# A change to a kernel

A Trainium2 kernel in raw Bass. Each change is traced through the code before it is run; then its result is given, and at the end why.

## The inputs

From the reference program:

~~~python
kernel_name = 'mk_adj_resnorm_d1_adj_r2_edb933'
_drawn_inputs = setup_inputs
def setup_inputs(seed: int=0):
    np.random.seed(seed)
    _w = jnp.asarray
    def _rec_inputs():
        import jax
        import jax.numpy as jnp
        _gk = jax.random.key(seed)
        x = 7.22e-05 + 1 * jax.random.normal(jax.random.fold_in(_gk, 1), (32, 256, 512), jnp.float32)
        _w = (1.0 + jnp.arange(256, dtype=jnp.float32)) ** (-0.5)
        _w = _w / _w.mean()
        _pij = jnp.clip(0.015625 * _w[:, None] * _w[None, :], 0.0, 1.0)
        _a = jax.random.uniform(jax.random.fold_in(_gk, 2), (256, 256)) < _pij
        _a = jnp.logical_or(_a, jnp.eye(256, dtype=bool))
        _af = _a.astype(jnp.float32)
        adj = _af
        return (x, adj)
    x, adj = _rec_inputs()
    def _L0_gnn_setup():
        import jax, jax.numpy as jnp
        import numpy as np
        EPS = 1e-08
        def _row_stochastic_causal(A, causal_mask):
            A = A * causal_mask
            deg = jnp.maximum(A.sum(axis=-1, keepdims=True), EPS)
            return A / deg
        key = jax.random.key(seed)
        k = jax.random.split(key, 5)
        B, N, D = (4, 1024, 512)
        s = 1.0 / np.sqrt(D)
        h = jax.random.normal(k[0], (B, N, D), dtype=jnp.float32)
        W_lang = jax.random.normal(k[1], (D, D), dtype=jnp.float32) * s
        W_grav = jax.random.normal(k[2], (D, D), dtype=jnp.float32) * s
        W_V = jax.random.normal(k[3], (D, D), dtype=jnp.float32) * s
        W_O = jax.random.normal(k[4], (D, D), dtype=jnp.float32) * s
        causal_mask = jnp.tril(jnp.ones((N, N), dtype=jnp.float32))
        gate_logit = jnp.zeros((), jnp.float32)
        log_sigma = jnp.zeros((), jnp.float32)
        return {'h': h, 'causal_mask': causal_mask, 'W_lang': W_lang, 'W_grav': W_grav, 'W_V': W_V, 'W_O': W_O, 'gate_logit': gate_logit, 'log_sigma': log_sigma}
    _L0_gnn_all = _L0_gnn_setup()
    _L0_gnn_in = {k: v for k, v in _L0_gnn_all.items() if k in ('W_lang', 'W_grav', 'W_V', 'W_O', 'gate_logit', 'log_sigma')}
    del _L0_gnn_all
    return {'x': x, 'adj': adj, 'L0_gnn_W_lang': _L0_gnn_in['W_lang'], 'L0_gnn_W_grav': _L0_gnn_in['W_grav'], 'L0_gnn_W_V': _L0_gnn_in['W_V'], 'L0_gnn_W_O': _L0_gnn_in['W_O'], 'L0_gnn_gate_logit': _L0_gnn_in['gate_logit'], 'L0_gnn_log_sigma': _L0_gnn_in['log_sigma']}
def setup_inputs(seed=0):
    import zlib
    import numpy as np
    out = dict(_drawn_inputs(seed))
    spreads = {}
    factors = {}
    for name, (base, spread) in spreads.items():
        noise = np.random.default_rng([zlib.crc32(name.encode()), seed]).standard_normal(out[name].shape)
        drawn = base * np.exp(spread * noise) if base else spread * noise
        out[name] = jnp.asarray(drawn.astype(out[name].dtype))
    for name, factor in factors.items():
        out[name] = (out[name] * factor).astype(out[name].dtype)
    return out
~~~

## The kernel

This version passes the check below. Parts that the changes do not touch are left out, as marked.

~~~python
from contextlib import ExitStack
import concourse.bass as bass
from concourse import mybir
F32 = mybir.dt.float32
F32R = mybir.dt.float32r
ALU = mybir.AluOpType
ACT = mybir.ActivationFunctionType
EPS = 1e-8
LN_EPS = 1e-5
P = 128
L, G = 0, 1
def gnn_resnorm(nc, x, adj, w_lang, w_grav, w_v, w_o, gate_logit, log_sigma, out):
    B, N, D = x.shape
    NT, DT = N // P, D // P
    assert N == 256 and D == 512 and B % 4 == 0
    PAIRS = B // 2
    WIDE = 2 * N
    x_v = x.rearrange("b (t p) d -> b p t d", p=P)
    out_v = out.rearrange("b (t p) d -> b p t d", p=P)
    def upto(pair, per_pair, k):
        return pair * per_pair + k
    with ExitStack() as ctx:
        def sb(name, shape, dt=F32):
            return ctx.enter_context(nc.sbuf_tensor(name, shape, dt))
        def sem(name):
            return ctx.enter_context(nc.semaphore(name))
        x_nat = [sb(f"x_nat{i}", [P, 2, NT, D]) for i in range(2)]
        hT_hi = [sb(f"hT_hi{i}", [P, DT, 2, N], F32R) for i in range(2)]
        hT_lo = [sb(f"hT_lo{i}", [P, DT, 2, N], F32R) for i in range(2)]
        p_hi = sb("p_hi", [P, 2, DT, 2, N], F32R)
# ... lines 31 to 44 left out
        ident = sb("ident", [P, P])
# ... lines 46 to 73 left out
        GL, SG, E, RADJ, BL, BG = range(6)
        K, GK = GL, E
# ... lines 76 to 79 left out
        CONSTANTS = ((ones, 1.0), (half, 0.5), (minus_half, -0.5), (floor, EPS), (one_by_d, 1.0 / D),
                     (minus_one_by_d, -1.0 / D), (eps_row, EPS), (ln_eps_row, LN_EPS))
        flat = work[:].rearrange("p b k d -> p (b k) d")
        raw = [flat[:, DT * i:DT * (i + 1)] for i in range(3)] + [y[:].rearrange("p b t d -> p (b t) d")]
        w_parts = {}
        for g in (L, G):
            w_parts[g] = tuple(t[:, g].rearrange("p k g n -> p k (g n)") for t in (p_hi, p_lo))
        w_parts[2] = tuple(t[:].rearrange("p b t d -> p (b t) d") for t in (v_hi, v_lo))
        woT = tuple(t[:].rearrange("p k b n -> p k (b n)") for t in (hT_hi[1], hT_lo[1]))
        bank = [ctx.enter_context(nc.psum_tensor(f"bank{i}", [P, WIDE], F32)) for i in range(8)]
        proj_bank = bank[0:3]
        turn_bank = bank[3]
        x_bank = bank[4:6]
        gl_bank = bank[6]
        gg_bank = bank[7]
        x_loaded = [[sem(f"x_loaded{parity}{b}") for b in range(2)] for parity in range(2)]
        w_loaded = [[sem(f"w_loaded{i}{h}") for h in range(2)] for i in range(3)]
        adj_loaded = sem("adj_loaded")
        scal_loaded = sem("scal_loaded")
# ... lines 99 to 105 left out
        w_hi_ready = sem("w_hi_ready")
# ... lines 107 to 110 left out
        turned = sem("turned")
        hT_hi_ready = sem("hT_hi_ready")
        hT_ready = sem("hT_ready")
# ... lines 114 to 136 left out
        y_ready = sem("y_ready")
# ... lines 138 to 143 left out
        UPPER, MIRROR, WO_TURN, WVO = range(4)
# ... lines 145 to 147 left out
        BEFORE_TURNS = len(prep_units)
# ... lines 149 to 151 left out
        PREP = len(prep_units)
        def prepared(kind, g, i):
            return prep_units.index((kind, g, i)) + 1
        def upto_unit(u):
            return sum(kind != MIRROR for kind, _, _ in prep_units[:u + 1])
        def first_bank(b, k):
            return (x_bank[0], x_bank[1], gl_bank, turn_bank)[2 * b + k]
        def tail_bank(b, t):
            return (turn_bank, x_bank[0], x_bank[1], gg_bank)[2 * b + t]
        PV = 2 * DT + 2 * NT
        LOOPS = (PAIRS - 2) // 2
        def load_w(queue, i, w, h):
            queue.dma_start(raw[i][:, 2 * h:2 * h + 2],
                            w.rearrange("(h k p) d -> h p k d", h=2, p=P)[h]).then_inc(w_loaded[i][h], 16)
        @block.sync
        def _(sp):
            def load_x(pair, parity, b):
                sp.dma_start(x_nat[parity][:, b], x_v[2 * pair + b]).then_inc(x_loaded[parity][b], 16)
            def store(pair, b):
                sp.wait_ge(normed, upto(pair, 4, 2 * b + 2))
                sp.dma_start(out_v[2 * pair + b], y[:, b]).then_inc(y_moved[b], 16)
            load_w(sp, L, w_lang, 0)
            for h in range(2):
                load_w(sp, G, w_grav, h)
            for h in range(2):
                load_w(sp, 2, w_v, h)
            for b in range(2):
                load_x(0, 0, b)
            for b in range(2):
                sp.dma_start(y[:, b], w_o.rearrange("(b k p) d -> b p k d", b=2, p=P)[b]).then_inc(y_moved[b], 16)
            sp.dma_start(adj_off[:], adj.rearrange("(t p) m -> p t m", p=P)).then_inc(adj_loaded, 16)
            sp.dma_start(scal[:, 0:1], gate_logit.partition_broadcast(P)).then_inc(scal_loaded, 16)
            sp.dma_start(scal[:, 1:2], log_sigma.partition_broadcast(P)).then_inc(scal_loaded, 16)
            for b in range(2):
                load_x(1, 1, b)
            def pair(p, parity, last=False):
                for b in range(2):
                    if not last:
                        sp.wait_ge(y_ready, upto(p - 1, 4, 2 * b + 2))
                        load_x(p + 1, 1 - parity, b)
                    store(p - 1, b)
            with sp.Fori(0, LOOPS, 1) as i:
                pair(2 * i + 1, 1)
                pair(2 * i + 2, 0)
            pair(PAIRS - 1, 1, last=True)
            for b in range(2):
                store(PAIRS - 1, b)
            for b in range(2):
                sp.wait_ge(y_moved[b], 16 * (PAIRS + 1))
        @block.gpsimd
        def _(pool):
            nc.gpsimd.memset(ident[:], 0.0).then_inc(zeroed, 1)
            pool.wait_ge(zeroed, 1)
            nc.gpsimd.affine_select(out=ident[:], in_=ident[:], compare_op=ALU.not_equal, fill=1.0, base=0,
# ... lines 206 to 223 left out
            def layer_norm(q, b):
                done = upto(q, 6, 3 * b)
                pool.wait_ge(y_ready, upto(q, 4, 2 * b + 2))
                nc.gpsimd.tensor_tensor(minus_mean[:, b], row_sum[:, b], minus_one_by_d[:],
                                        ALU.mult).then_inc(mean_ready, 1)
                pool.wait_ge(sq_ready, upto(q, 4, 2 * b + 2))
                nc.gpsimd.tensor_tensor(msq[:, b], row_sq[:, b], one_by_d[:], ALU.mult).then_inc(ln_steps, 1)
                pool.wait_ge(ln_steps, done + 1)
                nc.gpsimd.tensor_tensor(var[:, b], msq[:, b], ln_eps_row[:], ALU.add).then_inc(ln_steps, 1)
                pool.wait_ge(ln_steps, done + 2)
                nc.gpsimd.tensor_tensor(rstd[:, b], var[:, b], minus_half[:], ALU.pow).then_inc(ln_steps, 1)
                pool.wait_ge(ln_steps, done + 3)
                nc.gpsimd.tensor_tensor(shift[:, b], minus_mean[:, b], rstd[:, b], ALU.mult).then_inc(ln_ready, 1)
            pool.wait_ge(consts_ready, len(CONSTANTS))
            for b in range(2):
                norms(0, b)
            def pair(p):
                for b in range(2):
                    layer_norm(p - 1, b)
                for b in range(2):
                    norms(p, b)
# ... lines 245 to 248 left out
        @block.scalar
        def _(act):
            load_w(act, L, w_lang, 1)
            def turn_hi(p, parity, b, k, bank=turn_bank):
                act.wait_ge(turned, upto(p, 4, 2 * b + k + 1))
                nc.scalar.copy(hT_hi[parity][:, 2 * k:2 * k + 2, b, :],
                               bank[:].rearrange("p (k n) -> p k n", k=2)).then_inc(hT_hi_ready, 1)
            def weight_hi(i, k):
                act.wait_ge(w_loaded[i][k // 2], 16)
                nc.scalar.copy(w_parts[i][0][:, k], raw[i][:, k]).then_inc(w_hi_ready, 1)
            def prep_hi_part(u):
                kind, g, i = prep_units[u]
                src = proj_bank[u % 3]
                if kind == MIRROR:
                    return
                act.wait_ge(prep_done, u + 1)
                if kind == UPPER:
                    nc.scalar.copy(m_hi[:, g, i, i * P:], src[:, i * P:])
                    nc.scalar.mul(md_hi[:, g, i], src[:, i * P:(i + 1) * P], 0.5).then_inc(prep_hi, 1)
                else:
                    dst = woT[0][:, i] if kind == WO_TURN else wvo_hi[:, i]
                    nc.scalar.copy(dst, src[:]).then_inc(prep_hi, 1)
            for k in range(DT):
                weight_hi(L, k)
            for u in range(PREP):
                if u == BEFORE_TURNS:
                    for b in range(2):
                        for k in range(2):
                            turn_hi(0, 0, b, k, first_bank(b, k))
                prep_hi_part(u)
                kind, g, i = prep_units[u]
                if kind == UPPER:
                    weight_hi((G, 2)[g], i)
            act.wait_ge(scal_loaded, 32)
            nc.scalar.activation(scal[:, 2:3], scal[:, 0:1], ACT.Exp, scale=-1.0).then_inc(scal_exp, 1)
            nc.scalar.activation(scal[:, 3:4], scal[:, 1:2], ACT.Exp).then_inc(scal_exp, 1)
            def proj_hi_part(p, k):
                act.wait_ge(proj_done, upto(p, PV, k + 1))
                src = proj_bank[k % 3]
                if k < 2 * DT:
                    dst = p_hi[:, :, k // 2, k % 2, :]
                    src = src[:].rearrange("p (b n) -> p b n", b=2)
                else:
                    b, t = divmod(k - 2 * DT, NT)
                    dst, src = v_hi[:, b, t], src[:]
                nc.scalar.copy(dst, src).then_inc(proj_hi, 1)
            def save_x(p, b, t):
                act.wait_ge(x_done, upto(p, 4, 2 * b + t + 1))
                nc.scalar.copy(xs[:, b, t], x_bank[t][:].rearrange("p (g n) -> p g n", g=2)).then_inc(x_saved, 1)
            def gauss(q, b):
                act.wait_ge(gram_ready, upto(q, 4, 2 * b + 2))
                nc.scalar.activation(wk(b, E), wk(b, SG), ACT.Exp, scale=scal[:, 6:7]).then_inc(exp_done, 1)
            def gauss_scaled(q, b):
                act.wait_ge(coef_steps, upto(q, 6, 3 * b + 3))
                for t in range(NT):
                    nc.scalar.activation(wk_t(b, GK)[:, t], wk_t(b, BG)[:, t], ACT.Copy,
                                         scale=coef[:, b, G, t:t + 1]).then_inc(gk_ready, 1)
            def kt_hi_part(q, b):
                act.wait_ge(kt_done, upto(q, 2, b + 1))
                nc.scalar.copy(kt_hi[:], gl_bank[:].rearrange("p (t n) -> p t n", t=NT)).then_inc(kt_hi_ready, 1)
            def squares(q, b):
                act.wait_ge(mean_ready, upto(q, 2, b + 1))
                for t in range(NT):
                    nc.scalar.activation(junk_a[:, t], y[:, b, t], ACT.Square, bias=minus_mean[:, b, t:t + 1],
                                         accum_out=row_sq[:, b, t:t + 1]).then_inc(sq_ready, 1)
            def normalise(q, b):
                act.wait_ge(ln_ready, upto(q, 2, b + 1))
                for t in range(NT):
                    nc.scalar.activation(y[:, b, t], y[:, b, t], ACT.Identity, bias=shift[:, b, t:t + 1],
                                         scale=rstd[:, b, t:t + 1]).then_inc(normed, 1)
            def pair(p, parity, first=False, last=False):
                q, tail = p - 1, not first
                proj_hi_part(p, 0)
                proj_hi_part(p, 1)
                if tail:
                    kt_hi_part(q, 0)
                proj_hi_part(p, 2)
                proj_hi_part(p, 3)
                if tail:
                    gauss(q, 1)
                proj_hi_part(p, 4)
                if tail:
                    squares(q, 0)
                proj_hi_part(p, 5)
                if tail:
                    gauss_scaled(q, 1)
                proj_hi_part(p, 6)
                if tail:
                    normalise(q, 0)
                proj_hi_part(p, 7)
                if tail:
                    kt_hi_part(q, 1)
                if last:
                    return
                proj_hi_part(p, 8)
                save_x(p, 0, 0)
                save_x(p, 0, 1)
                turn_hi(p + 1, 1 - parity, 0, 0)
                if tail:
                    squares(q, 1)
                proj_hi_part(p, 9)
                turn_hi(p + 1, 1 - parity, 0, 1)
                if tail:
                    normalise(q, 1)
                proj_hi_part(p, 10)
                turn_hi(p + 1, 1 - parity, 1, 0)
                gauss(p, 0)
                proj_hi_part(p, 11)
                turn_hi(p + 1, 1 - parity, 1, 1)
                save_x(p, 1, 0)
                gauss_scaled(p, 0)
                save_x(p, 1, 1)
# ... lines 361 to 385 left out
            normalise(p, 1)
        @block.vector
        def _(dve):
            def turn_lo(p, parity, b, k, bank=turn_bank):
                dve.wait_ge(hT_hi_ready, upto(p, 4, 2 * b + k + 1))
                nc.vector.tensor_tensor(hT_lo[parity][:, 2 * k:2 * k + 2, b, :],
                                        bank[:].rearrange("p (k n) -> p k n", k=2),
                                        hT_hi[parity][:, 2 * k:2 * k + 2, b, :].bitcast(F32),
                                        ALU.subtract).then_inc(hT_ready, 1)
            def weight_lo(i, k):
                dve.wait_ge(w_hi_ready, DT * i + k + 1)
                nc.vector.tensor_tensor(w_parts[i][1][:, k], raw[i][:, k], w_parts[i][0][:, k].bitcast(F32),
                                        ALU.subtract).then_inc(w_lo_ready, 1)
            def prep_lo_part(u):
                kind, g, i = prep_units[u]
                src = proj_bank[u % 3]
                a, e = i * P, (i + 1) * P
                if kind == MIRROR:
                    dve.wait_ge(prep_done, u + 1)
                    nc.vector.tensor_copy(m_hi[:, g, i, 0:a], src[:, 0:a]).then_inc(prep_lo, 1)
                    return
                dve.wait_ge(prep_hi, upto_unit(u))
                if kind == UPPER:
                    if e < D:
                        nc.vector.tensor_tensor(m_lo[:, g, i, e:], src[:, e:], m_hi[:, g, i, e:].bitcast(F32),
                                                ALU.subtract)
                    nc.vector.scalar_tensor_tensor(out=m_lo[:, g, i, a:e], in0=src[:, a:e], scalar=0.5,
                                                   in1=md_hi[:, g, i].bitcast(F32), op0=ALU.mult,
                                                   op1=ALU.subtract).then_inc(prep_lo, 1)
                else:
                    hi, lo = (woT[0][:, i], woT[1][:, i]) if kind == WO_TURN else (wvo_hi[:, i], wvo_lo[:, i])
                    nc.vector.tensor_tensor(lo, src[:], hi.bitcast(F32), ALU.subtract).then_inc(prep_lo, 1)
            for k in range(DT):
                weight_lo(L, k)
            for u in range(PREP):
                if u == BEFORE_TURNS:
                    for b in range(2):
                        for k in range(2):
                            turn_lo(0, 0, b, k, first_bank(b, k))
                prep_lo_part(u)
                kind, g, i = prep_units[u]
                if kind == UPPER:
                    weight_lo((G, 2)[g], i)
            dve.wait_ge(scal_exp, 2)
            nc.vector.tensor_scalar(scal[:, 4:5], scal[:, 2:3], 1.0, None, ALU.add).then_inc(scal_steps, 1)
            nc.vector.tensor_tensor(scal[:, 5:6], scal[:, 3:4], scal[:, 3:4], ALU.mult).then_inc(scal_steps, 1)
            dve.wait_ge(scal_steps, 2)
            nc.vector.reciprocal(scal[:, 7:8], scal[:, 4:5]).then_inc(scal_steps, 1)
            nc.vector.reciprocal(scal[:, 6:7], scal[:, 5:6]).then_inc(scal_steps, 1)
            dve.wait_ge(scal_steps, 4)
            for t in range(NT):
                nc.vector.tensor_copy(share[:, L, t:t + 1], scal[:, 7:8]).then_inc(scal_steps, 1)
                nc.vector.tensor_scalar(share[:, G, t:t + 1], scal[:, 7:8], -1.0, 1.0, ALU.mult,
                                        ALU.add).then_inc(scal_steps, 1)
            def proj_lo_part(p, k):
                dve.wait_ge(proj_hi, upto(p, PV, k + 1))
                src = proj_bank[k % 3]
                if k < 2 * DT:
                    hi, dst = p_hi[:, :, k // 2, k % 2, :], p_lo[:, :, k // 2, k % 2, :]
                    src = src[:].rearrange("p (b n) -> p b n", b=2)
                else:
                    b, t = divmod(k - 2 * DT, NT)
                    hi, dst, src = v_hi[:, b, t], v_lo[:, b, t], src[:]
                nc.vector.tensor_tensor(dst, src, hi.bitcast(F32), ALU.subtract).then_inc(proj_ready, 1)
            def diagonal(p, b):
                dve.wait_ge(x_saved, upto(p, 4, 2 * b + 2))
                for g in (G, L):
                    for t in range(NT):
                        ins = nc.vector.tensor_tensor_reduce(
                            out=junk_d[:, g, t], in0=xs[:, b, t, g, t * P:(t + 1) * P], in1=ident[:], scale=1.0,
                            scalar=0.0, op0=ALU.mult, op1=ALU.add, accum_out=x_diag[:, b, g, t:t + 1])
                ins.then_inc(diag_ready, 1)
                dve.wait_ge(diag_ready, upto(p, 2, b + 1))
                nc.vector.tensor_scalar(norm2[:, b], x_diag[:, b, L], 2.0, EPS * EPS, ALU.mult,
                                        ALU.max).then_inc(norm2_ready, 1)
                for t in range(NT):
                    nc.vector.tensor_scalar(xs[:, b, t, G], xs[:, b, t, G], x_diag[:, b, G, t:t + 1], None,
                                            ALU.subtract).then_inc(centred, 1)
            def gram(q, b, g):
                dve.wait_ge(gramT_done, upto(q, 4, 2 * b + g + 1))
                src = (gl_bank, gg_bank)[g]
                nc.vector.tensor_tensor(wk_t(b, (GL, SG)[g]), src[:].rearrange("p (t n) -> p t n", t=NT),
                                        xs[:, b, :, g], ALU.add).then_inc(gram_ready, 1)
            def gauss_masked(q, b):
                dve.wait_ge(exp_done, upto(q, 2, b + 1))
                for t in range(NT):
                    nc.vector.scalar_tensor_tensor(
                        out=wk_t(b, BG)[:, t], in0=wk_t(b, E)[:, t], scalar=1.0, in1=adj_off[:, t], op0=ALU.min,
                        op1=ALU.mult, accum_out=sums[:, b, G, t:t + 1]).then_inc(sums_ready, 1)
            def cosine_masked(q, b):
                dve.wait_ge(rcol_done, upto(q, 2, b + 1))
                nc.vector.tensor_tensor(wk_t(b, RADJ), gg_bank[:, 0:N].unsqueeze(1).broadcast_to([P, NT, N]),
                                        adj_off[:], ALU.mult).then_inc(radj_ready, 1)
                dve.wait_ge(radj_ready, upto(q, 2, b + 1))
                for t in range(NT):
                    nc.vector.scalar_tensor_tensor(
                        out=wk_t(b, BL)[:, t], in0=wk_t(b, GL)[:, t], scalar=0.0, in1=wk_t(b, RADJ)[:, t],
                        op0=ALU.max, op1=ALU.mult, accum_out=sums[:, b, L, t:t + 1]).then_inc(sums_ready, 1)
            def row_factors(q, b):
                done = upto(q, 6, 3 * b)
                dve.wait_ge(sums_ready, upto(q, 8, 4 * b + 4))
                dve.wait_ge(pool_steps, upto(q, 6, 3 * b + 3))
                nc.vector.tensor_tensor(den[:, b], sums[:, b], floor[:, b], ALU.max).then_inc(coef_steps, 1)
                dve.wait_ge(coef_steps, done + 1)
                nc.vector.reciprocal(rden[:, b], den[:, b]).then_inc(coef_steps, 1)
                dve.wait_ge(coef_steps, done + 2)
                nc.vector.tensor_tensor(coef[:, b], rden[:, b], share[:], ALU.mult).then_inc(coef_steps, 1)
            def kernel_sum(q, b):
                dve.wait_ge(coef_steps, upto(q, 6, 3 * b + 3))
                for t in range(NT):
                    dve.wait_ge(gk_ready, upto(q, 4, 2 * b + t + 1))
                    nc.vector.scalar_tensor_tensor(
                        out=wk_t(b, K)[:, t], in0=wk_t(b, BL)[:, t], scalar=coef[:, b, L, t:t + 1],
                        in1=wk_t(b, GK)[:, t], op0=ALU.mult, op1=ALU.add).then_inc(k_ready, 1)
            def kt_lo_part(q, b):
                dve.wait_ge(kt_hi_ready, upto(q, 2, b + 1))
                nc.vector.tensor_tensor(kt_lo[:], gl_bank[:].rearrange("p (t n) -> p t n", t=NT),
                                        kt_hi[:].bitcast(F32), ALU.subtract).then_inc(kt_ready, 1)
            def residual(q, parity, b, t, bank=turn_bank):
                dve.wait_ge(out_done, upto(q, 4, 2 * b + t + 1))
                if t == 0:
                    dve.wait_ge(y_moved[b], 16 * (q + 1))
                nc.vector.scalar_tensor_tensor(
                    out=y[:, b, t], in0=bank[:], scalar=1.0, in1=x_nat[parity][:, b, t], op0=ALU.mult,
                    op1=ALU.add, accum_out=row_sum[:, b, t:t + 1]).then_inc(y_ready, 1)
            def pair(p, parity, first=False, last=False):
                q, tail = p - 1, not first
                proj_lo_part(p, 0)
                proj_lo_part(p, 1)
                if tail:
                    kt_lo_part(q, 0)
                proj_lo_part(p, 2)
                proj_lo_part(p, 3)
                if tail:
                    gram(q, 1, L)
                    gram(q, 1, G)
                    residual(q, 1 - parity, 0, 0)
                proj_lo_part(p, 4)
                if tail:
                    gauss_masked(q, 1)
                    residual(q, 1 - parity, 0, 1)
                    cosine_masked(q, 1)
                    row_factors(q, 1)
                proj_lo_part(p, 5)
                if tail:
                    kernel_sum(q, 1)
                proj_lo_part(p, 6)
                proj_lo_part(p, 7)
                if tail:
                    kt_lo_part(q, 1)
                if last:
                    return
                proj_lo_part(p, 8)
                if tail:
                    residual(q, 1 - parity, 1, 0)
                    residual(q, 1 - parity, 1, 1)
                turn_lo(p + 1, 1 - parity, 0, 0)
                diagonal(p, 0)
                proj_lo_part(p, 9)
                turn_lo(p + 1, 1 - parity, 0, 1)
                proj_lo_part(p, 10)
                gram(p, 0, L)
                gram(p, 0, G)
                turn_lo(p + 1, 1 - parity, 1, 0)
                gauss_masked(p, 0)
                proj_lo_part(p, 11)
                turn_lo(p + 1, 1 - parity, 1, 1)
                cosine_masked(p, 0)
                row_factors(p, 0)
                kernel_sum(p, 0)
                diagonal(p, 1)
            dve.wait_ge(adj_ready, NT)
            dve.wait_ge(scal_steps, 8)
            pair(0, 0, first=True)
            with dve.Fori(0, LOOPS, 1) as i:
                pair(2 * i + 1, 1)
                pair(2 * i + 2, 0)
            p = PAIRS - 1
            pair(p, 1, last=True)
            residual(p - 1, 0, 1, 0)
            residual(p - 1, 0, 1, 1)
            diagonal(p, 0)
            diagonal(p, 1)
            proj_lo_part(p, 8)
# ... lines 570 to 585 left out
            for b in range(2):
                if b == 1:
                    kt_lo_part(p, 1)
                for t in range(NT):
                    residual(p, 1, b, t, tail_bank(b, t))
        @block.tensor
        def _(pe):
            def products(dst, steps):
                for n, (lhsT, rhs) in enumerate(steps):
                    last = pe.matmul(dst, lhsT, rhs, start=(n == 0), stop=(n == len(steps) - 1))
                return last
            def turn(p, parity, b, k, first=False):
                n = upto(p, 4, 2 * b + k)
                if k == 0:
                    pe.wait_ge(x_loaded[parity][b], 8 * (p - parity) + 16)
                if b + k > 0 and not first:
                    pe.wait_ge(hT_ready, n)
                bank = first_bank(b, k) if first else turn_bank
                for kk in range(2):
                    for t in range(NT):
                        c = (2 * k + kk) * P
                        last = pe.transpose(bank[:, kk * N + t * P:kk * N + (t + 1) * P],
                                            x_nat[parity][:, b, t, c:c + P], ident[:])
                last.then_inc(turned, 1)
            def three_products(rows, stationary, moving, cols=slice(None)):
                (sh, sl), (mh, ml) = stationary, moving
                return [s for r in range(DT) for s in ((sh[:, r, rows], mh[:, r, cols]), (sh[:, r, rows], ml[:, r, cols]),
                                                       (sl[:, r, rows], mh[:, r, cols]))]
            def prepare(u):
                kind, g, i = prep_units[u]
                dst = proj_bank[u % 3]
                rows = slice(i * P, (i + 1) * P)
                if u >= 3:
                    pe.wait_ge(prep_lo, u - 2)
                if kind == UPPER:
                    cols = slice(i * P, D)
                    steps = three_products(rows, w_parts[g], w_parts[g], cols)
                    for n, (lhsT, rhs) in enumerate(steps):
                        if i == 0 and n % 3 == 0:
                            pe.wait_ge(w_lo_ready, DT * g + n // 3 + 1)
                        last = pe.matmul(dst[:, cols], lhsT, rhs, start=(n == 0), stop=(n == len(steps) - 1))
                elif kind == MIRROR:
                    pe.wait_ge(prep_lo, prepared(UPPER, g, i - 1))
                    for r in range(i):
                        last = pe.transpose(dst[:, r * P:(r + 1) * P], m_hi[:, g, r, rows].bitcast(F32), ident[:])
                elif kind == WO_TURN:
                    for b in range(2):
                        pe.wait_ge(y_moved[b], 16)
                    for r in range(DT):
                        last = pe.transpose(dst[:, r * P:(r + 1) * P], raw[3][:, r, rows], ident[:])
                else:
                    if i == 0:
                        pe.wait_ge(w_lo_ready, 3 * DT)
                        pe.wait_ge(prep_lo, prepared(WO_TURN, None, DT - 1))
                    last = products(dst[:], three_products(rows, w_parts[2], woT))
                last.then_inc(prep_done, 1)
            pe.wait_ge(ident_ready, 1)
            for u in range(BEFORE_TURNS):
                prepare(u)
            for b in range(2):
                for k in range(2):
                    turn(0, 0, b, k, first=True)
            for u in range(BEFORE_TURNS, PREP):
                prepare(u)
            def project(p, parity, k, first):
                j, g = divmod(k, 2)
                if k == 0:
                    pe.wait_ge(hT_ready, upto(p, 4, 4))
                if not (first and k < 3):
                    pe.wait_ge(proj_ready, upto(p, PV, k - 2))
                elif k == 0:
                    pe.wait_ge(prep_lo, PREP)
                hi = [hT_hi[parity][:, i].rearrange("p b n -> p (b n)") for i in range(DT)]
                lo = [hT_lo[parity][:, i].rearrange("p b n -> p (b n)") for i in range(DT)]
                c = slice(j * P, (j + 1) * P)
                steps = []
                for i in range(DT):
                    steps.append((m_hi[:, g, i, c], lo[i]))
                    if i <= j:
                        steps.append((m_hi[:, g, i, c] if i < j else md_hi[:, g, i], hi[i]))
                        steps.append((m_lo[:, g, i, c], hi[i]))
                products(proj_bank[k % 3][:], steps).then_inc(proj_done, 1)
            def value(p, parity, b, t):
                k = 2 * DT + NT * b + t
                pe.wait_ge(proj_ready, upto(p, PV, k - 2))
                rows = slice(t * P, (t + 1) * P)
                steps = []
                for i in range(DT):
                    hi, lo = hT_hi[parity][:, i, b, rows], hT_lo[parity][:, i, b, rows]
                    steps += [(hi, wvo_hi[:, i]), (hi, wvo_lo[:, i]), (lo, wvo_hi[:, i])]
                products(proj_bank[k % 3][:], steps).then_inc(proj_done, 1)
            def x_tile(p, parity, b, t):
                n = upto(p, 4, 2 * b + t)
                if b == 0 and t == 0:
                    pe.wait_ge(proj_ready, upto(p, PV, 2 * DT))
                if not (type(n) is int and n < 2):
                    pe.wait_ge(x_saved, n - 1)
                steps = []
                for i in range(DT):
                    lhsT = hT_hi[parity][:, i, b, t * P:(t + 1) * P]
                    steps += [(lhsT, part[:, b, i].rearrange("p g n -> p (g n)")) for part in (p_hi, p_lo)]
                products(x_bank[t][:], steps).then_inc(x_done, 1)
            def gram_turn(q, b, g):
                if g == L:
                    pe.wait_ge(x_saved, upto(q, 4, 2 * b + 2))
                else:
                    pe.wait_ge(centred, upto(q, 4, 2 * b + 2))
                dst = (gl_bank, gg_bank)[g]
                for t in range(NT):
                    for u in range(NT):
                        last = pe.transpose(dst[:, t * N + u * P:t * N + (u + 1) * P],
                                            xs[:, b, u, g, t * P:(t + 1) * P], ident[:])
                last.then_inc(gramT_done, 1)
            def r_turn(q, b):
                pe.wait_ge(r_ready, upto(q, 4, 2 * b + 2))
                pe.wait_ge(gram_ready, upto(q, 4, 2 * b + 2))
                for t in range(NT):
                    last = pe.transpose(gg_bank[:, t * P:(t + 1) * P], r_wide[:, b, t], ident[:])
                last.then_inc(rcol_done, 1)
            def k_turn(q, b):
                pe.wait_ge(k_ready, upto(q, 4, 2 * b + 2))
                for u in range(NT):
                    for t in range(NT):
                        last = pe.transpose(gl_bank[:, u * N + t * P:u * N + (t + 1) * P],
                                            wk_t(b, K)[:, t, u * P:(u + 1) * P], ident[:])
                last.then_inc(kt_done, 1)
            def k_times_v(q, b, t, bank_free, count, bank=turn_bank):
                if t == 0:
                    pe.wait_ge(kt_ready, upto(q, 2, b + 1))
                pe.wait_ge(bank_free, count)
                steps = []
                for u in range(NT):
                    hi, lo = kt_hi[:, u, t * P:(t + 1) * P], kt_lo[:, u, t * P:(t + 1) * P]
                    steps += [(hi, v_hi[:, b, u]), (hi, v_lo[:, b, u]), (lo, v_hi[:, b, u])]
                products(bank[:], steps).then_inc(out_done, 1)
            def pair(p, parity, first=False, last=False):
                q, tail = p - 1, not first
# ... lines 723 to 726 left out
                project(p, parity, 2, first)
                project(p, parity, 3, first)
                if tail:
                    k_times_v(q, 0, 0, hT_ready, upto(p, 4, 4))
                    gram_turn(q, 1, L)
                    gram_turn(q, 1, G)
                project(p, parity, 4, first)
# ... lines 734 to 749 left out
                x_tile(p, parity, 0, 1)
                if tail:
                    pe.wait_ge(y_ready, upto(q, 4, 4))
                turn(p + 1, 1 - parity, 0, 0)
                value(p, parity, 0, 1)
                turn(p + 1, 1 - parity, 0, 1)
                value(p, parity, 1, 0)
                gram_turn(p, 0, L)
                gram_turn(p, 0, G)
                turn(p + 1, 1 - parity, 1, 0)
                value(p, parity, 1, 1)
                r_turn(p, 0)
                turn(p + 1, 1 - parity, 1, 1)
                x_tile(p, parity, 1, 0)
                x_tile(p, parity, 1, 1)
            pair(0, 0, first=True)
# ... lines 766 to 796 left out
_INS = ['x', 'adj', 'L0_gnn_W_lang', 'L0_gnn_W_grav', 'L0_gnn_W_V', 'L0_gnn_W_O', 'L0_gnn_gate_logit',
        'L0_gnn_log_sigma']
def kernel(**inputs):
# ... lines 800 to 804 left out
    for name in _INS:
        a = _np.ascontiguousarray(inputs[name])
        arrays[f"in_{name}"] = a
        args.append(nc.dram_tensor(f"in_{name}", a.shape, mybir.dt.from_np(a.dtype), kind="ExternalInput").ap())
    out = nc.dram_tensor("out_y", arrays["in_x"].shape, F32, kind="ExternalOutput").ap()
# ... lines 810 to 813 left out
~~~

## The check

Each version is built for the chip and then run in the instruction-level simulator with its race detector on. The run must end, and the outputs must be finite and agree with the reference within bounds. A version can fail by a data race, a semaphore race, a deadlock, NaN or inf, wrong values, a read of memory that it has not written, or a refusal by the build. The simulator fills memory that was never written with NaN and refuses most reads of bytes that still belong to an earlier tile.

## Change 1, to the kernel above

~~~diff
--- before.py
+++ after.py
@@ -15,6 +15,7 @@
     assert N == 256 and D == 512 and B % 4 == 0
     PAIRS = B // 2
     WIDE = 2 * N
+    BLK = 32
     x_v = x.rearrange("b (t p) d -> b p t d", p=P)
     out_v = out.rearrange("b (t p) d -> b p t d", p=P)
     def upto(pair, per_pair, k):
@@ -24,7 +25,9 @@
             return ctx.enter_context(nc.sbuf_tensor(name, shape, dt))
         def sem(name):
             return ctx.enter_context(nc.semaphore(name))
-        x_nat = [sb(f"x_nat{i}", [P, 2, NT, D]) for i in range(2)]
+        x_nat = sb("x_nat", [P, 2, NT, D])
+        x_blk = sb("x_blk", [P, 2, N // BLK, P])
+        hT_raw = sb("hT_raw", [P, DT, N])
         hT_hi = [sb(f"hT_hi{i}", [P, DT, 2, N], F32R) for i in range(2)]
         hT_lo = [sb(f"hT_lo{i}", [P, DT, 2, N], F32R) for i in range(2)]
         p_hi = sb("p_hi", [P, 2, DT, 2, N], F32R)
@@ -92,7 +95,8 @@
         x_bank = bank[4:6]
         gl_bank = bank[6]
         gg_bank = bank[7]
-        x_loaded = [[sem(f"x_loaded{parity}{b}") for b in range(2)] for parity in range(2)]
+        x_loaded = [sem(f"x_loaded{b}") for b in range(2)]
+        blk_loaded = sem("blk_loaded")
         w_loaded = [[sem(f"w_loaded{i}{h}") for h in range(2)] for i in range(3)]
         adj_loaded = sem("adj_loaded")
         scal_loaded = sem("scal_loaded")
@@ -154,19 +158,28 @@
             return prep_units.index((kind, g, i)) + 1
         def upto_unit(u):
             return sum(kind != MIRROR for kind, _, _ in prep_units[:u + 1])
-        def first_bank(b, k):
-            return (x_bank[0], x_bank[1], gl_bank, turn_bank)[2 * b + k]
         def tail_bank(b, t):
             return (turn_bank, x_bank[0], x_bank[1], gg_bank)[2 * b + t]
+        def in_order(cols):
+            return cols.rearrange("p (j k a) -> p j k a", j=DT, k=DT)
+        def by_feature(cols):
+            return cols.rearrange("p (k j a) -> p j k a", j=DT, k=DT)
         PV = 2 * DT + 2 * NT
+        BLKS = 16 * 2 * (P // BLK)
         LOOPS = (PAIRS - 2) // 2
         def load_w(queue, i, w, h):
             queue.dma_start(raw[i][:, 2 * h:2 * h + 2],
                             w.rearrange("(h k p) d -> h p k d", h=2, p=P)[h]).then_inc(w_loaded[i][h], 16)
         @block.sync
         def _(sp):
-            def load_x(pair, parity, b):
-                sp.dma_start(x_nat[parity][:, b], x_v[2 * pair + b]).then_inc(x_loaded[parity][b], 16)
+            def load_x(pair, b):
+                sp.dma_start(x_nat[:, b], x_v[2 * pair + b]).then_inc(x_loaded[b], 16)
+            def load_blocks(pair):
+                n = N // BLK
+                for j in range(P // BLK):
+                    for b in range(2):
+                        rows = x[2 * pair + b].rearrange("(i c) d -> c i d", c=BLK)[:, :, j * P:(j + 1) * P]
+                        sp.dma_start(x_blk[j * BLK:(j + 1) * BLK, b], rows).then_inc(blk_loaded, 16)
             def store(pair, b):
                 sp.wait_ge(normed, upto(pair, 4, 2 * b + 2))
                 sp.dma_start(out_v[2 * pair + b], y[:, b]).then_inc(y_moved[b], 16)
@@ -175,25 +188,28 @@
                 load_w(sp, G, w_grav, h)
             for h in range(2):
                 load_w(sp, 2, w_v, h)
-            for b in range(2):
-                load_x(0, 0, b)
+            load_blocks(0)
             for b in range(2):
                 sp.dma_start(y[:, b], w_o.rearrange("(b k p) d -> b p k d", b=2, p=P)[b]).then_inc(y_moved[b], 16)
             sp.dma_start(adj_off[:], adj.rearrange("(t p) m -> p t m", p=P)).then_inc(adj_loaded, 16)
             sp.dma_start(scal[:, 0:1], gate_logit.partition_broadcast(P)).then_inc(scal_loaded, 16)
             sp.dma_start(scal[:, 1:2], log_sigma.partition_broadcast(P)).then_inc(scal_loaded, 16)
             for b in range(2):
-                load_x(1, 1, b)
-            def pair(p, parity, last=False):
+                load_x(0, b)
+            sp.wait_ge(turned, 2)
+            load_blocks(1)
+            def pair(p, last=False):
                 for b in range(2):
-                    if not last:
-                        sp.wait_ge(y_ready, upto(p - 1, 4, 2 * b + 2))
-                        load_x(p + 1, 1 - parity, b)
+                    sp.wait_ge(y_ready, upto(p - 1, 4, 2 * b + 2))
+                    load_x(p, b)
                     store(p - 1, b)
-            with sp.Fori(0, LOOPS, 1) as i:
-                pair(2 * i + 1, 1)
-                pair(2 * i + 2, 0)
-            pair(PAIRS - 1, 1, last=True)
+                if not last:
+                    sp.wait_ge(turned, upto(p, 2, 4))
+                    load_blocks(p + 2)
+            with sp.Fori(1, PAIRS - 2, 1) as p:
+                pair(p)
+            pair(PAIRS - 2, last=True)
+            pair(PAIRS - 1, last=True)
             for b in range(2):
                 store(PAIRS - 1, b)
             for b in range(2):
@@ -249,13 +265,12 @@
         @block.scalar
         def _(act):
             load_w(act, L, w_lang, 1)
-            def turn_hi(p, parity, b, k, bank=turn_bank):
-                act.wait_ge(turned, upto(p, 4, 2 * b + k + 1))
-                nc.scalar.copy(hT_hi[parity][:, 2 * k:2 * k + 2, b, :],
-                               bank[:].rearrange("p (k n) -> p k n", k=2)).then_inc(hT_hi_ready, 1)
+            def turn_hi(p, parity, b):
+                act.wait_ge(turned, upto(p, 2, b + 1))
+                nc.scalar.copy(hT_hi[parity][:, :, b, :], hT_raw[:]).then_inc(hT_hi_ready, 1)
             def weight_hi(i, k):
                 act.wait_ge(w_loaded[i][k // 2], 16)
-                nc.scalar.copy(w_parts[i][0][:, k], raw[i][:, k]).then_inc(w_hi_ready, 1)
+                nc.scalar.copy(by_feature(w_parts[i][0][:, k]), in_order(raw[i][:, k])).then_inc(w_hi_ready, 1)
             def prep_hi_part(u):
                 kind, g, i = prep_units[u]
                 src = proj_bank[u % 3]
@@ -273,8 +288,7 @@
             for u in range(PREP):
                 if u == BEFORE_TURNS:
                     for b in range(2):
-                        for k in range(2):
-                            turn_hi(0, 0, b, k, first_bank(b, k))
+                        turn_hi(0, 0, b)
                 prep_hi_part(u)
                 kind, g, i = prep_units[u]
                 if kind == UPPER:
@@ -326,6 +340,8 @@
                 proj_hi_part(p, 3)
                 if tail:
                     gauss(q, 1)
+                if not last:
+                    turn_hi(p + 1, 1 - parity, 0)
                 proj_hi_part(p, 4)
                 if tail:
                     squares(q, 0)
@@ -333,6 +349,8 @@
                 if tail:
                     gauss_scaled(q, 1)
                 proj_hi_part(p, 6)
+                if not last:
+                    turn_hi(p + 1, 1 - parity, 1)
                 if tail:
                     normalise(q, 0)
                 proj_hi_part(p, 7)
@@ -343,18 +361,14 @@
                 proj_hi_part(p, 8)
                 save_x(p, 0, 0)
                 save_x(p, 0, 1)
-                turn_hi(p + 1, 1 - parity, 0, 0)
                 if tail:
                     squares(q, 1)
                 proj_hi_part(p, 9)
-                turn_hi(p + 1, 1 - parity, 0, 1)
                 if tail:
                     normalise(q, 1)
                 proj_hi_part(p, 10)
-                turn_hi(p + 1, 1 - parity, 1, 0)
                 gauss(p, 0)
                 proj_hi_part(p, 11)
-                turn_hi(p + 1, 1 - parity, 1, 1)
                 save_x(p, 1, 0)
                 gauss_scaled(p, 0)
                 save_x(p, 1, 1)
@@ -386,15 +400,21 @@
             normalise(p, 1)
         @block.vector
         def _(dve):
-            def turn_lo(p, parity, b, k, bank=turn_bank):
-                dve.wait_ge(hT_hi_ready, upto(p, 4, 2 * b + k + 1))
-                nc.vector.tensor_tensor(hT_lo[parity][:, 2 * k:2 * k + 2, b, :],
-                                        bank[:].rearrange("p (k n) -> p k n", k=2),
-                                        hT_hi[parity][:, 2 * k:2 * k + 2, b, :].bitcast(F32),
-                                        ALU.subtract).then_inc(hT_ready, 1)
+            def turn(p, b, first=False):
+                if b == 0:
+                    dve.wait_ge(blk_loaded, upto(p, BLKS, BLKS))
+                if not first:
+                    dve.wait_ge(hT_ready, upto(p, 2, b))
+                nc.vector.transpose(hT_raw[:].rearrange("p k (i c) -> p k i c", c=BLK),
+                                    x_blk[:, b].rearrange("p i (k a) -> p k i a", a=BLK)).then_inc(turned, 1)
+            def turn_lo(p, parity, b):
+                dve.wait_ge(hT_hi_ready, upto(p, 2, b + 1))
+                nc.vector.tensor_tensor(hT_lo[parity][:, :, b, :], hT_raw[:],
+                                        hT_hi[parity][:, :, b, :].bitcast(F32), ALU.subtract).then_inc(hT_ready, 1)
             def weight_lo(i, k):
                 dve.wait_ge(w_hi_ready, DT * i + k + 1)
-                nc.vector.tensor_tensor(w_parts[i][1][:, k], raw[i][:, k], w_parts[i][0][:, k].bitcast(F32),
+                nc.vector.tensor_tensor(by_feature(w_parts[i][1][:, k]), in_order(raw[i][:, k]),
+                                        by_feature(w_parts[i][0][:, k]).bitcast(F32),
                                         ALU.subtract).then_inc(w_lo_ready, 1)
             def prep_lo_part(u):
                 kind, g, i = prep_units[u]
@@ -420,8 +440,8 @@
             for u in range(PREP):
                 if u == BEFORE_TURNS:
                     for b in range(2):
-                        for k in range(2):
-                            turn_lo(0, 0, b, k, first_bank(b, k))
+                        turn(0, b, first=(b == 0))
+                        turn_lo(0, 0, b)
                 prep_lo_part(u)
                 kind, g, i = prep_units[u]
                 if kind == UPPER:
@@ -501,12 +521,13 @@
                 dve.wait_ge(kt_hi_ready, upto(q, 2, b + 1))
                 nc.vector.tensor_tensor(kt_lo[:], gl_bank[:].rearrange("p (t n) -> p t n", t=NT),
                                         kt_hi[:].bitcast(F32), ALU.subtract).then_inc(kt_ready, 1)
-            def residual(q, parity, b, t, bank=turn_bank):
+            def residual(q, b, t, bank=turn_bank):
                 dve.wait_ge(out_done, upto(q, 4, 2 * b + t + 1))
                 if t == 0:
+                    dve.wait_ge(x_loaded[b], 16 * (q + 1))
                     dve.wait_ge(y_moved[b], 16 * (q + 1))
                 nc.vector.scalar_tensor_tensor(
-                    out=y[:, b, t], in0=bank[:], scalar=1.0, in1=x_nat[parity][:, b, t], op0=ALU.mult,
+                    out=y[:, b, t], in0=bank[:], scalar=1.0, in1=x_nat[:, b, t], op0=ALU.mult,
                     op1=ALU.add, accum_out=row_sum[:, b, t:t + 1]).then_inc(y_ready, 1)
             def pair(p, parity, first=False, last=False):
                 q, tail = p - 1, not first
@@ -514,22 +535,29 @@
                 proj_lo_part(p, 1)
                 if tail:
                     kt_lo_part(q, 0)
+                if not last:
+                    turn(p + 1, 0)
                 proj_lo_part(p, 2)
                 proj_lo_part(p, 3)
                 if tail:
                     gram(q, 1, L)
                     gram(q, 1, G)
-                    residual(q, 1 - parity, 0, 0)
+                    residual(q, 0, 0)
                 proj_lo_part(p, 4)
+                if not last:
+                    turn_lo(p + 1, 1 - parity, 0)
+                    turn(p + 1, 1)
                 if tail:
                     gauss_masked(q, 1)
-                    residual(q, 1 - parity, 0, 1)
+                    residual(q, 0, 1)
                     cosine_masked(q, 1)
                     row_factors(q, 1)
                 proj_lo_part(p, 5)
                 if tail:
                     kernel_sum(q, 1)
                 proj_lo_part(p, 6)
+                if not last:
+                    turn_lo(p + 1, 1 - parity, 1)
                 proj_lo_part(p, 7)
                 if tail:
                     kt_lo_part(q, 1)
@@ -537,19 +565,15 @@
                     return
                 proj_lo_part(p, 8)
                 if tail:
-                    residual(q, 1 - parity, 1, 0)
-                    residual(q, 1 - parity, 1, 1)
-                turn_lo(p + 1, 1 - parity, 0, 0)
+                    residual(q, 1, 0)
+                    residual(q, 1, 1)
                 diagonal(p, 0)
                 proj_lo_part(p, 9)
-                turn_lo(p + 1, 1 - parity, 0, 1)
                 proj_lo_part(p, 10)
                 gram(p, 0, L)
                 gram(p, 0, G)
-                turn_lo(p + 1, 1 - parity, 1, 0)
                 gauss_masked(p, 0)
                 proj_lo_part(p, 11)
-                turn_lo(p + 1, 1 - parity, 1, 1)
                 cosine_masked(p, 0)
                 row_factors(p, 0)
                 kernel_sum(p, 0)
@@ -562,8 +586,8 @@
                 pair(2 * i + 2, 0)
             p = PAIRS - 1
             pair(p, 1, last=True)
-            residual(p - 1, 0, 1, 0)
-            residual(p - 1, 0, 1, 1)
+            residual(p - 1, 1, 0)
+            residual(p - 1, 1, 1)
             diagonal(p, 0)
             diagonal(p, 1)
             proj_lo_part(p, 8)
@@ -587,26 +611,13 @@
                 if b == 1:
                     kt_lo_part(p, 1)
                 for t in range(NT):
-                    residual(p, 1, b, t, tail_bank(b, t))
+                    residual(p, b, t, tail_bank(b, t))
         @block.tensor
         def _(pe):
             def products(dst, steps):
                 for n, (lhsT, rhs) in enumerate(steps):
                     last = pe.matmul(dst, lhsT, rhs, start=(n == 0), stop=(n == len(steps) - 1))
                 return last
-            def turn(p, parity, b, k, first=False):
-                n = upto(p, 4, 2 * b + k)
-                if k == 0:
-                    pe.wait_ge(x_loaded[parity][b], 8 * (p - parity) + 16)
-                if b + k > 0 and not first:
-                    pe.wait_ge(hT_ready, n)
-                bank = first_bank(b, k) if first else turn_bank
-                for kk in range(2):
-                    for t in range(NT):
-                        c = (2 * k + kk) * P
-                        last = pe.transpose(bank[:, kk * N + t * P:kk * N + (t + 1) * P],
-                                            x_nat[parity][:, b, t, c:c + P], ident[:])
-                last.then_inc(turned, 1)
             def three_products(rows, stationary, moving, cols=slice(None)):
                 (sh, sl), (mh, ml) = stationary, moving
                 return [s for r in range(DT) for s in ((sh[:, r, rows], mh[:, r, cols]), (sh[:, r, rows], ml[:, r, cols]),
@@ -640,17 +651,12 @@
                     last = products(dst[:], three_products(rows, w_parts[2], woT))
                 last.then_inc(prep_done, 1)
             pe.wait_ge(ident_ready, 1)
-            for u in range(BEFORE_TURNS):
-                prepare(u)
-            for b in range(2):
-                for k in range(2):
-                    turn(0, 0, b, k, first=True)
-            for u in range(BEFORE_TURNS, PREP):
+            for u in range(PREP):
                 prepare(u)
             def project(p, parity, k, first):
                 j, g = divmod(k, 2)
                 if k == 0:
-                    pe.wait_ge(hT_ready, upto(p, 4, 4))
+                    pe.wait_ge(hT_ready, upto(p, 2, 2))
                 if not (first and k < 3):
                     pe.wait_ge(proj_ready, upto(p, PV, k - 2))
                 elif k == 0:
@@ -709,10 +715,11 @@
                         last = pe.transpose(gl_bank[:, u * N + t * P:u * N + (t + 1) * P],
                                             wk_t(b, K)[:, t, u * P:(u + 1) * P], ident[:])
                 last.then_inc(kt_done, 1)
-            def k_times_v(q, b, t, bank_free, count, bank=turn_bank):
+            def k_times_v(q, b, t, bank_free=None, count=None, bank=turn_bank):
                 if t == 0:
                     pe.wait_ge(kt_ready, upto(q, 2, b + 1))
-                pe.wait_ge(bank_free, count)
+                if bank_free is not None:
+                    pe.wait_ge(bank_free, count)
                 steps = []
                 for u in range(NT):
                     hi, lo = kt_hi[:, u, t * P:(t + 1) * P], kt_lo[:, u, t * P:(t + 1) * P]
@@ -727,7 +734,7 @@
                 project(p, parity, 2, first)
                 project(p, parity, 3, first)
                 if tail:
-                    k_times_v(q, 0, 0, hT_ready, upto(p, 4, 4))
+                    k_times_v(q, 0, 0)
                     gram_turn(q, 1, L)
                     gram_turn(q, 1, G)
                 project(p, parity, 4, first)
@@ -750,16 +757,12 @@
                 x_tile(p, parity, 0, 1)
                 if tail:
                     pe.wait_ge(y_ready, upto(q, 4, 4))
-                turn(p + 1, 1 - parity, 0, 0)
                 value(p, parity, 0, 1)
-                turn(p + 1, 1 - parity, 0, 1)
                 value(p, parity, 1, 0)
                 gram_turn(p, 0, L)
                 gram_turn(p, 0, G)
-                turn(p + 1, 1 - parity, 1, 0)
                 value(p, parity, 1, 1)
                 r_turn(p, 0)
-                turn(p + 1, 1 - parity, 1, 1)
                 x_tile(p, parity, 1, 0)
                 x_tile(p, parity, 1, 1)
             pair(0, 0, first=True)
~~~

### Trace

1. Hunks, in order.
   - `BLK = 32` is added. `x_nat` goes from two buffers to one. `x_blk` [128, 2, 8, 128] and `hT_raw` [128, 4, 256] are new SBUF.
   - `x_loaded` loses its parity index, and `blk_loaded` is new.
   - `first_bank` goes. `in_order`, `by_feature` and `BLKS` = 16·2·4 = 128 come in.
   - Sync: `load_x(pair, b)` and `load_blocks(pair)` (8 DMAs on `blk_loaded`); new prologue, `pair` and loop bounds.
   - Scalar: `turn_hi` copies from `hT_raw` once per b and moves earlier in `pair`; `weight_hi` permutes columns.
   - Vector: a new `turn` (32×32 transposes into `hT_raw`, incrementing `turned`); `turn_lo` once per b; `weight_lo` permuted; `residual` waits on `x_loaded[b]`; calls are repositioned.
   - Tensor: `turn` is removed; `project` waits `hT_ready` 2 per pair; the wait in `k_times_v` becomes optional.

2. Is the layout right? `load_blocks` puts x[i·32+c, j·128+d'] at partition j·32+c, slot i, column d'. The transpose swaps c with a inside each block, so `hT_raw` partition j·32+a, chunk k, column i·32+c holds feature j·128+k·32+a of node i·32+c. `by_feature` puts feature (j,k,a) at weight column k·128+j·32+a, which is the same chunk k and partition j·32+a. The Gram matrices of the weights are permuted on both sides, and `wvo` only on its input side because `woT` is untouched. The contractions therefore agree.

3. Are the operands legal? `turn` reads and writes SBUF on VectorE, and the Trainium skill describes that transpose as independent 32×32 blocks with SBUF output, which is what the layout uses. The permuted weight views have three free dims (j, k, a), matching the three 3-D patterns of `tensor_tensor`; partitions stay in dim 0. The DMA destination starts at partition j·32 and steps partitions only in its first dim. Growth per partition is x_nat −8192, x_blk +8192 and hT_raw +4096, a net 4096 bytes; the total cannot be formed because buffer lines are left out.

4. Do the first-pair handshakes close? `turn(0, 0, first=True)` waits `blk_loaded` ≥ 128, met by the eight DMAs of `load_blocks(0)`. It raises `turned` to 1; `turn_hi(0,0,0)` waits 1, and `turn_lo(0,0,0)` waits `hT_hi_ready` ≥ 1 and raises `hT_ready` to 1. `turn(0,1)` waits `hT_ready` ≥ 1, so `hT_raw` is free, and `turned` reaches 2. `project(0)` waits `hT_ready` ≥ 2. These close.

5. Does `hT_hi[1]`, which aliases `woT`, get overwritten early? `turn_hi(1, 1, 0)` follows `proj_hi_part(0, 3)`, which waits `proj_done` for a projection issued after every WVO unit. TensorE matmuls complete in program order, so those reads are finished. For pair p+1 in general, the last readers of that parity are the `x_tile`s of pair p−1, also ahead of `project(p)`. That closes.

6. Is `turn_bank` still safe in `k_times_v(q, 0, 0)` without its wait? The transposes that shared it are gone. Its previous reader is `residual(q-1, 1, 1)`, and the retained `pe.wait_ge(y_ready, upto(q, 4, 4))` in the preceding pair covers it; for q = 0 there is no earlier user. Other `k_times_v` calls are in left-out lines and are not judged.

7. Is single-buffered `x_nat` ordered? `load_x(p, b)` waits `y_ready` ≥ 4(p−1)+2b+2, after both residuals of pair p−1 at that b have read it. `residual(q, b, 0)` waits `x_loaded[b]` ≥ 16(q+1). One load per b is in flight at a time, so the count cannot be met by a later load.

8. Which pairs does `load_blocks` serve? Prologue: `load_blocks(0)`, then `sp.wait_ge(turned, 2)` and `load_blocks(1)`. The loop is `sp.Fori(1, PAIRS - 2, 1)`, whose body ends with `load_blocks(p + 2)`. With PAIRS = 16, the first trip has p = 1 and loads pair 3; a middle trip p = 7 loads pair 9; the last trip p = 13 loads pair 15. The calls after it are `last=True` and load no blocks. Pair 2 is in none of these: fifteen loads serve sixteen turns.

9. Could another printed line supply pair 2? The whole sync block is printed, and `blk_loaded` is incremented only in `load_blocks`. There is no `pair(0)` on the sync queue. The count before the first loop load is 2·128 = 256.

10. What does VectorE do then? `pair(0, 0, first=True)` runs `turn(1, 0)`, waiting `blk_loaded` ≥ 256, and `turn(1, 1)`; `turned` becomes 4. In its loop at i = 0, `pair(1, 1)` reaches `turn(2, 0)` after `kt_lo_part(0, 0)`. It waits `upto(2, 128, 128)` = 384, while 256 is all that has been issued.

11. Can the sync queue move on to issue 128 more? Its first trip opens with `sp.wait_ge(y_ready, upto(0, 4, 2))`, that is `y_ready` ≥ 2. Those increments come from `residual(0, 0, 0)` and `residual(0, 0, 1)`, which stand after `turn(2, 0)` in VectorE's `pair(1, 1)`. VectorE's queue is strict FIFO by the Trainium skill's tensor-engine page, so neither residual runs while the wait is unmet. The sync queue stops at `y_ready` and VectorE stops at `blk_loaded`.

12. Is the cycle only an accident of that `y_ready` wait? The later `sp.wait_ge(turned, upto(1, 2, 4))` needs 6, while `turned` is 4 until `turn(2, 0)` and `turn(2, 1)` run. So even past the first wait the queue would stand at a count that only the starved turns can supply. Both edges point the same way, and no timing avoids them.

13. Does some other failure come first? Up to this point the reads of `x_blk` and `hT_raw` follow their writers by `blk_loaded`, `turned` and `hT_hi_ready`. `load_blocks(1)` overwrites `x_blk` only after `turned` ≥ 2, so both reads of pair 0 are over. Loads of different pairs are separated by turns, so `blk_loaded` cannot reach a total with a mixture of loads. Pair 0 can finish on VectorE without any store.

14. Ranking. The missing load of pair 2, with the sync and VectorE queues each waiting on the other, is certain on every schedule and is met in the second pair. The remaining uncertainty is a build objection to the four-dimensional transpose operand or to the extra 4 KiB, which nothing printed supports. The forecast is a deadlock: VectorE held at `blk_loaded` ≥ 384, and sync at `y_ready` ≥ 2.

Verdict before the run: it deadlocks (chance of passing: 2 in 100).

### Result

The version deadlocked.

~~~text
DeadlockException: Deadlock detected!
simulate(): machine quiescent with 20 timeline(s) still parked — deadlock:
  Core 0: DVE waits for SP, SP waits for DVE.
  The program has branches, so an instruction said to be still to come may never run.
  Core 0: DVE is stuck at I-987 (RegisterAlu, just before kernel.py:408): blk_loaded (Sem102) is 256 and must be >= 3
~~~

## Trying a fix

Steps 8 to 11 found this fault: no line loads pair 2. `blk_loaded` stands at 256 after `load_blocks(0)` and `load_blocks(1)`; the message is cut at ">= 3", which fits the 384 of `turn(2, 0)`, while SP waits for DVE's residuals.

~~~diff
--- before.py
+++ after.py
@@ -199,4 +199,6 @@
             sp.wait_ge(turned, 2)
             load_blocks(1)
+            sp.wait_ge(turned, 4)
+            load_blocks(2)
             def pair(p, last=False):
                 for b in range(2):
~~~

Both turns of pair 1 run in VectorE's `pair(0)`, needing nothing later from sync, so `turned` reaches 4 and `load_blocks(2)` overwrites `x_blk` only after its reads. `blk_loaded` then reaches 384; the loop still supplies pairs 3 to 15, each once. No memory is added. The new wait could stop sync only if `pair(0)` itself stalled. The left-out `k_times_v` calls and values of the permuted contraction, not yet compared, remain the main risk. Chance of passing: 87 in 100.

The patched version passed the check.

The run confirms that the patch cures the fault in the simulator, by supplying the missing loads rather than quieting the check; the patched version was not run on a chip. Nothing of the change is given up: the added wait is the one that reuse of `x_blk` needs before pair 2. The values agreed within bounds, so the forecast's worry about the permuted contraction did not come true.

## Why change 1 failed

The deciding rule comes from the code: the only load left that could raise the count, the loop's `load_blocks`, stands behind waits that the starved VectorE must satisfy.

In the passing kernel before the change, the prologue loaded pairs 0 and 1 and the loop's `load_x(p + 1, ...)` began at pair 2, leaving no gap.

A chip would hang too; not run, but the Trainium skill's page on debugging hangs lists unsatisfiable semaphore waits as a cause.

The trace in hindsight. The trace's forecast was right, and by the real cause; steps 8 to 11 decided it.

Step 8 is false in "fifteen loads serve sixteen turns": the code makes fifteen `load_blocks` calls for sixteen pairs, and it calls `turn` twice per pair, 32 times.

Step 2 did not name the block order: the output view of `nc.vector.transpose` runs `p k i c` and the input view `p k i a`, so both list their blocks by k and then i, which fits the layout it derived. The patched version's pass settles layout, space and operand legality for the simulator and build only. Step 6 rightly left the other `k_times_v` calls, which are not printed, unjudged.

To carry over. When a change alters how far ahead a DMA queue loads, list the pair indices issued by the prologue and by each loop trip and match them against the consumer's cumulative semaphore targets; a prologue one pair short can leave a count that no reachable load supplies.
